# A change to a kernel

A Trainium2 kernel in raw Bass. Each change is traced through the code before it is run; then its result is given, and at the end why.

## The inputs

The reference program's inputs, by name, type and shape:

~~~text
x: float32 [64, 64, 1024]
itok_B_0_15: int32 [64]
itok_B_1_14: int32 [64]
L0_cond_weights: float32 [16, 64, 64]
L0_ffn_router_w: float32 [8, 1024]
L0_ffn_router_b: float32 [8]
L0_ffn_A: float32 [8, 16, 1024]
L0_ffn_Bm: float32 [8, 1024, 16]
L1_cond_weight: float32 [16, 1024, 1024]
L1_ffn_base_w: float32 [1024, 1024]
L1_ffn_base_b: float32 [1024]
L1_ffn_A: float32 [64, 1024]
L1_ffn_B: float32 [16, 1024, 64]
L1_ffn_router_w: float32 [16, 1024]
~~~

## The kernel

This version passes the check below. Parts that the changes do not touch are left out, as marked.

~~~python
from contextlib import ExitStack
import concourse.bass as bass
from concourse import mybir
F32 = mybir.dt.float32
F32R = mybir.dt.float32r
I32 = mybir.dt.int32
ALU = mybir.AluOpType
ACT = mybir.ActivationFunctionType
AX = mybir.AxisListType
P = 128
NB, C, D = 64, 64, 1024
KC = D // P
NW = 16
E0, R0 = 8, 16
E1, R1 = 16, 64
Z0 = E0 + E0 * R0
Z1 = R1 + E1
Z2 = 2 * R1 + E1
GB = 4
GR = GB * C
GT = GR // P
NG = NB // GB
RING = 4
PAIRS_MAX = (NB + NW) // 2
SLOTS = 2 * PAIRS_MAX + 16
LATE = 6
DUMMY = NB
BIG = 3.0e38
NT = NB // 2
TOK = NB * C
NX = 2 * TOK // P + E1
FIRST = 8
MIXED = 5
KEPT = FIRST + MIXED
HELD = 4
FAR = KEPT - HELD - 2
LAST = NT - KEPT
DRING = 4
FRING = 4
HRING = 8
HALF = D // 2
PARTS = 2 * KC
T_LOAD, T_STORE, T_ADAPTER = 0, SLOTS, 2 * SLOTS
T_START = T_ADAPTER + NW + 1
T_ODD = T_START + NW + 2
T_USED = T_ODD + NW + 1
T_PLAN = T_USED + 1
T_ALONE = T_PLAN + NW + 1
T_BATCH = T_ALONE + SLOTS // 2
T_END = T_BATCH + NB
# ... lines 51 to 54 left out
ORDER = [t for i in range(LAST + 1) for t in finishes(i)]
def mixed(s):
    return [(FIRST + n // 16, n % 16) for n in range(s * MIXED * 16 // NX, (s + 1) * MIXED * 16 // NX)]
class Chain:
    def __init__(self, engine, sem, value=0):
        self.engine, self.sem, self.value = engine, sem, value
    def __call__(self, instruction):
        instruction.then_inc(self.sem, 1)
        self.value = self.value + 1
        self.engine.wait_ge(self.sem, self.value)
def bcast(ap, axis, n):
    shape = list(ap.shape)
    shape.insert(axis, n)
    return ap.unsqueeze(axis).broadcast_to(shape)
def build(nc, xT, id0, id1, w0, p0T, rb0, b0T, w1T, baseT, q1T, bias1, out):
    acts = nc.dram_tensor("act_scratch", (2 * NB + SLOTS, P, KC * C), F32, kind="Internal").ap()
    x1s, yTs = acts[0:NB, :, :], acts[NB:2 * NB + SLOTS, :, :]
    rhs = nc.dram_tensor("rh_scratch", (NB + SLOTS, C, Z2), F32, kind="Internal").ap()
    dls = nc.dram_tensor("delta_scratch", (NX * P, D), F32, kind="Internal").ap()
    bas = nc.dram_tensor("base_scratch", (FAR, P, D), F32, kind="Internal").ap()
    ctx = ExitStack()
    with ctx:
        def sem(name):
            return ctx.enter_context(nc.semaphore(name))
        def sb(stack, name, shape, dt=F32):
            return stack.enter_context(nc.sbuf_tensor(name, shape, dt))
        with ExitStack() as s:
            ga = [sb(s, f"ga{i}", [P, D]) for i in range(FRING)]
            gb = [sb(s, f"gb{i}", [P, D]) for i in range(FRING)]
            fin = [sb(s, f"fin{i}", [P, D]) for i in range(FRING)]
            x1t = [sb(s, f"x1t{i}", [P, 2, KC, C]) for i in range(FRING)]
        w = sb(ctx, "w", [P, 2, KC, D], F32R)
        w_hi, w_lo = w[:, 0, :, :], w[:, 1, :, :]
        experts = w[:, :, :, :].rearrange("p a k d -> p (a k d)")
        ident = sb(ctx, "ident", [P, P])
        before = sb(ctx, "before", [P, P], F32R)
        ones = sb(ctx, "ones", [P, P], F32R)
        iota = sb(ctx, "iota", [P, P])
        table = sb(ctx, "table", [1, T_END], I32)
        ids0 = sb(ctx, "ids0", [1, NB], I32)
        bias = sb(ctx, "bias", [P, KC])
        desc0 = sb(ctx, "desc0", [P, GT, E0])
        desc1 = sb(ctx, "desc1", [P, E1])
        rbias = sb(ctx, "rbias", [P, E0])
        sm = sb(ctx, "sm", [P, 10, GT, E0])
        sv = sb(ctx, "sv", [P, 8, GT])
        tok = sb(ctx, "tok", [P, NT])
        gate = sb(ctx, "gate", [P, 2, NT])
        slots = sb(ctx, "slots", [P, 2 * NT], I32)
        rows = sb(ctx, "rows", [P, NX], I32)
        etab = sb(ctx, "etab", [1, NX], I32)
        with ExitStack() as s:
            xg = [sb(s, f"xg{i}", [P, KC, GR]) for i in range(RING)]
            x1g = [sb(s, "x1g0", [P, GB, KC, C])]
            p0 = sb(s, "p0", [P, KC, Z0])
            w0tab = sb(s, "w0tab", [P, NW * C])
            w0blk = [sb(s, f"w0blk{i}", [P, GT, P]) for i in range(2)]
            zsb = sb(s, "zsb", [P, GT, Z0])
            hw0 = sb(s, "hw0", [P, GT, E0 * R0])
            b0raw = sb(s, "b0raw", [P, D])
            q1raw = sb(s, "q1raw", [P, KC, Z1])
            idx = sb(s, "idx", [P, 1280])
        base_hi = sb(ctx, "base_hi", [P, KC, D], F32R)
        base_lo = sb(ctx, "base_lo", [P, KC, D], F32R)
# ... lines 119 to 124 left out
            held = [sb(s, f"held{i}", [P, D]) for i in range(HELD)]
            dl = [sb(s, f"dl{i}", [P, D]) for i in range(DRING)]
        raw = sb(ctx, "raw", [P, KC, D])
        xp_hi = sb(ctx, "xp_hi", [P, KC, P], F32R)
        xp_lo = sb(ctx, "xp_lo", [P, KC, P], F32R)
        xp = sb(ctx, "xp", [P, 2, 2, KC, C])
        with ExitStack() as s:
            x1g.append(sb(s, "x1g1", [P, GB, KC, C]))
        with ExitStack() as s:
            yp = sb(s, "yp", [P, D])
            yT = sb(s, "yT", [P, 2, KC, C])
        nat = [sb(ctx, f"nat{i}", [P, D]) for i in range(2)]
        with ExitStack() as s:
            b0_hi = sb(s, "b0_hi", [P, D], F32R)
            b0_lo = sb(s, "b0_lo", [P, D], F32R)
            h0_hi = sb(s, "h0_hi", [P, GR], F32R)
            h0_lo = sb(s, "h0_lo", [P, GR], F32R)
        with ExitStack() as s:
            yq_hi = sb(s, "yq_hi", [P, KC, P], F32R)
            yq_lo = sb(s, "yq_lo", [P, KC, P], F32R)
# ... lines 145 to 147 left out
            q2 = sb(s, "q2", [P, KC, 2 * Z1], F32R)
# ... lines 149 to 160 left out
        def kept_home(t):
            return held[t - FAR] if FAR <= t < FAR + HELD else nat[t % 2]
        psum = ctx.enter_context(nc.psum_tensor("psum", [P, 8 * 512], F32))
        def bank(i, n=1):
            return psum[:, i * 512:(i + n) * 512]
        z_ps = bank(0)[:, 0:GT * Z0].rearrange("p (m z) -> p m z", m=GT)
        yz_ps = bank(1)[:, 0:GT * Z0].rearrange("p (m z) -> p m z", m=GT)
        h0T_ps = bank(2)[:, 0:GR]
        rh_ps = bank(2)[:, 0:2 * Z1]
        def hwT_ps(m):
            return bank(2 + m % 2 * 5)[:, 0:2 * P].rearrange("p (a r) -> p a r", a=2)
        def turned(f, h):
            return bank((0, 1, 2, 7)[f % 2 * 2 + h])
        const_in = sem("const_in")
# ... lines 175 to 178 left out
        w0_in = sem("w0_in")
        xp_first = sem("xp_first")
        raw_in = [sem(f"raw_in{i}") for i in range(KC)]
        xg_in = [sem(f"xg_in{i}") for i in range(RING)]
        x1_out = [sem(f"x1_out{i}") for i in range(2)]
        iota_done = sem("iota_done")
        ident_done = sem("ident_done")
        index_chain = sem("index_chain")
        gate_chain = sem("gate_chain")
# ... lines 188 to 190 left out
        table_ready = sem("table_ready")
        const_split_hi = sem("const_split_hi")
# ... lines 193 to 197 left out
        yz_done = sem("yz_done")
        shift0 = sem("shift0")
        exp0 = sem("exp0")
        hw0_ready = sem("hw0_ready")
        h0T_done = sem("h0T_done")
        h0_hi_done = sem("h0_hi_done")
        h0_lo_done = sem("h0_lo_done")
        o_done = sem("o_done")
        x1_added = sem("x1_added")
        w_hi_done = sem("w_hi_done")
        w_lo_done = sem("w_lo_done")
# ... lines 209 to 302 left out
        id_row_i = idx[0:NW, 960:1024].bitcast(I32)
        hotT_f = idx[0:NW, 1024:1088]
        npw_f = idx[0:NW, 1088:1152]
        prefix_ps = bank(7)[0:NB, 0:16]
        npb_ps = bank(7)[0:NB, 16:32]
        npc_ps = bank(7)[0:NW, 32:33]
        nseq_ps = bank(7)[0:NW, 33:34]
        pos_ps = bank(7)[0:NB, 34:35]
        start_ps = bank(7)[0:NB, 35:35 + NW + 2]
        odd_ps = bank(7)[0:NB, 54:55]
        rows_ps = bank(7)[0:1, 64:64 + T_PLAN]
        assert 64 + T_PLAN <= 320 and 512 + T_END <= 956
        fill_ps = bank(7)[0:1, 320:320 + SLOTS]
        home_ps = bank(7)[0:NB, 416:416 + NW + 2]
        batch_ps = bank(7)[0:1, 440:440 + NB]
        block = ctx.enter_context(nc.Block())
        def w_used(e):
            return e.value_load(table[0:1, T_USED:T_USED + 1], min_val=1, max_val=NW)
        def start_of(e, u):
            return e.value_load(table[0:1, bass.ds(T_START + u, 1)], min_val=0, max_val=PAIRS_MAX)
        def xp_of(j, total, ks, b=slice(0, 2)):
            return xp[:, bass.ds(slot_of(j, total), 1), b, ks, :].rearrange("p a b i c -> p (a b) i c")
        def alone(e, j):
# ... lines 326 to 336 left out
        def _(sp):
            def load_x(g, slot):
                sp.dma_start(xg[slot][:, :, :], xT[bass.ds(g, 1), :, :, :].rearrange("g p i r -> p (g i) r")
                             ).then_inc(xg_in[slot], 16)
            for q in range(2):
                ks = slice(q * KC // 2, (q + 1) * KC // 2)
                sp.dma_start(p0[:, ks, :], p0T[:, ks, :]).then_inc(p0_in[q], 16)
                sp.dma_start(xg[0][:, ks, :], xT[0, :, ks, :]).then_inc(xg_first[q], 16)
            load_x(1, 1)
            sp.dma_start(b0raw[:, :], b0T).then_inc(b0_in, 16)
            for g in range(2, RING):
                load_x(g, g)
            sp.dma_start(q1raw[:, :, :], q1T).then_inc(const_in, 16)
            sp.dma_start(bias[:, :], bias1).then_inc(const_in, 16)
            def store_x(g, slot):
                sp.wait_ge(x1_added, 4 * g + 4)
                sp.dma_start(x1s[bass.ds(g * GB, GB), :, :].rearrange("b p (i c) -> p b i c", c=C),
                             x1g[slot % 2][:, :, :, :]).then_inc(x1_out[slot % 2], 16)
            with sp.Fori(0, NG // RING - 1) as t:
                g0 = t * RING
                for s in range(RING):
                    store_x(g0 + s, s)
                    load_x(g0 + s + RING, s)
            for s in range(RING):
                store_x(NG - RING + s, s)
            for s in range(2):
                sp.wait_ge(x1_out[s], 16 + 16 * (NG // 2))
            sp.wait_ge(table_ready, 1)
            used = w_used(sp)
            total = start_of(sp, used)
# ... lines 367 to 491 left out
        def _(pool):
# ... lines 493 to 497 left out
            pool.memset(x1g[0][0:1, 0, 0, 4:5], 0.0).then_inc(yp_dve, 1)
            pool.memset(x1g[0][0:1, 0, 0, 5:6], 0.0).then_inc(yq_lo_done, 1)
            pool.memset(x1g[0][0:1, 0, 0, 6:7], 0.0).then_inc(yT_ready, 1)
            pool.memset(x1g[0][0:1, 0, 0, 7:8], 0.0).then_inc(rh_done, 1)
            pool.memset(x1g[0][0:1, 0, 0, 8:9], 0.0).then_inc(rhl_ready, 1)
            pool.memset(x1g[0][0:1, 0, 0, 9:10], 0.0).then_inc(base_lo_done, 1)
            for s in range(2):
                pool.memset(x1g[s][0:1, 0, 0, 0:1], 0.0).then_inc(x1_out[s], 16)
            pool.memset(ident[:, :], 0.0).then_inc(ident_done, 1)
            pool.memset(xp[:, 0, 0, 0:2, :], 1.0).then_inc(ident_done, 1)
            pool.wait_ge(ident_done, 2)
            pool.affine_select(out=ident[:, :], in_=ident[:, :], compare_op=ALU.not_equal, fill=1.0,
                               base=0, pattern=[[-1, P]], channel_multiplier=1).then_inc(ident_done, 1)
            pool.affine_select(out=xp[:, 0, 1, 0:2, :].rearrange("p i c -> p (i c)"),
                               in_=xp[:, 0, 0, 0:2, :].rearrange("p i c -> p (i c)"), compare_op=ALU.is_gt, fill=0.0,
                               base=0, pattern=[[1, P]], channel_multiplier=-1).then_inc(ident_done, 1)
            for s in range(2):
                pool.memset(w0blk[s][:, :, :], 0.0).then_inc(blk_zero, 1)
            pool.wait_ge(blk_zero, 2)
            pool.wait_ge(w0_in, 16 * 3)
            def w0_block(g, slot):
                for m in range(GT):
                    for h in range(2):
                        a = pool.value_load(ids0[0:1, bass.ds(g * GB + m * 2 + h, 1)], min_val=0, max_val=NW - 1)
                        last = pool.tensor_copy(w0blk[slot][h * C:(h + 1) * C, m, h * C:(h + 1) * C],
                                                w0tab[h * C:(h + 1) * C, bass.ds(a * C, C)])
                        last.then_inc(blk_ready, 1)
            def w0_blocks(t):
                for s in range(2):
                    pool.wait_ge(yz_done, 2 * t + s - 1)
                    w0_block(2 * t + s, s)
            for g in range(RING):
                if g >= 2:
                    pool.wait_ge(yz_done, g - 1)
                w0_block(g, g % 2)
            pool.wait_ge(table_ready, 1)
            a0 = pool.value_load(table[0:1, T_ADAPTER:T_ADAPTER + 1], min_val=0, max_val=NW)
            for g in range(RING, NG):
                pool.wait_ge(yz_done, g - 1)
                w0_block(g, g % 2)
                if g - RING < KC:
                    i = g - RING
                    pool.dma_start(raw[:, i, :], w1T[bass.ds(a0, 1), i, :, :].rearrange("a p k -> p (a k)")
                                   ).then_inc(raw_in[i], 16)
            used = w_used(pool)
            total = start_of(pool, used)
            pool.wait_ge(const_split, 2)
            for h in range(2):
                b = pool.value_load(table[0:1, T_LOAD + h:T_LOAD + h + 1], min_val=0, max_val=NB - 1)
                for s in range(2):
                    pool.wait_ge(x1_out[s], (b // (2 * GB)) * 16 + 32)
                pool.dma_start(xp[:, bass.ds(slot_of(0, total), 1), h, :, :].rearrange("p a i c -> p (a i) c"),
                               x1s[bass.ds(b, 1), :, :].rearrange("b p (i c) -> p (b i) c", c=C)).then_inc(xp_first, 16)
            for s in range(2):
                pool.wait_ge(x1_out[s], 16 + 16 * (NG // 2))
            with pool.Fori(1, used + 1) as u:
                a = pool.value_load(table[0:1, bass.ds(T_ADAPTER + u, 1)], min_val=0, max_val=NW)
# ... lines 555 to 577 left out
        def _(act):
# ... lines 579 to 583 left out
            for h in range(2):
                act.dma_start(w0tab[h * C:(h + 1) * C, :], w0).then_inc(w0_in, 16)
            def w_high(i, n_in):
                act.wait_ge(raw_in[i], n_in)
                act.activation(w_hi[:, i, :], raw[:, i, :], ACT.Copy).then_inc(w_hi_done, 1)
            def z_copy(g):
                act.wait_ge(z_done, g + 1)
                act.activation(zsb[:, :, :], z_ps, ACT.Copy).then_inc(z_copied, 1)
            def group0(g, last=False):
                act.wait_ge(shift0, g + 1)
                act.activation(sm[:, 1, :, :], sm[:, 0, :, :], ACT.Exp).then_inc(exp0, 1)
                act.wait_ge(h0T_done, g + 1)
                act.activation(h0_hi[:, :], h0T_ps, ACT.Copy).then_inc(h0_hi_done, 1)
                if not last:
                    z_copy(g + 1)
            z_copy(0)
            act.wait_ge(b0_in, 16)
            act.activation(b0_hi[:, :], b0raw[:, :], ACT.Copy).then_inc(const_split_hi, 1)
            group0(0)
            act.wait_ge(const_in, 16 * 2)
            act.activation(q2[:, :, 0:Z1], q1raw[:, :, :], ACT.Copy).then_inc(const_split_hi, 1)
            with act.Fori(1, NG - KC - 1) as g:
                group0(g)
            for g in range(NG - KC - 1, NG):
                if g < NG - 1:
                    w_high(g - (NG - KC - 1), 16)
                group0(g, last=g == NG - 1)
            def x_high(j, half):
                ks = slice(half * KC // 2, (half + 1) * KC // 2)
                if isinstance(j, int):
                    act.wait_ge(xp_first, 32)
                else:
                    act.wait_ge(xp_in, 32 * j)
                act.activation(xp_hi[:, ks, :].rearrange("p i (b c) -> p b i c", b=2), xp_of(j, total, ks),
                               ACT.Copy).then_inc(xp_hi_done, 1)
            def y_copy(j, alone):
                act.wait_ge(yT_done, 2 * j + 2)
# ... lines 621 to 768 left out
        def _(dve):
# ... lines 770 to 814 left out
            def index_3():
                dve.wait_ge(idx_pe, 3)
                link(dve.tensor_copy(pos_b, pos_ps))
                link(ts(tmp_f[:, 0:NW + 2], iota_f[0:NB, 0:NW + 2], pos_b, None, ALU.is_equal))
                link(tt(tmp_f[:, 32:32 + NW + 2], home_ps, tmp_f[:, 0:NW + 2], ALU.mult))
                link(dve.reduce_sum(home_f, tmp_f[:, 32:32 + NW + 2], AX.X))
                link(tt(home_f, home_f, q_f, ALU.add))
                link(ts(home_hot_f, iota_f[0:NB, 0:NB], home_f, None, ALU.is_equal))
                link(tt(tmp_f[:, 0:NW + 2], start_ps, tmp_f[:, 0:NW + 2], ALU.mult))
                link(dve.reduce_sum(first_f, tmp_f[:, 0:NW + 2], AX.X))
                link(dve.scalar_tensor_tensor(out=slot_f, in0=first_f, scalar=2.0, in1=q_f,
                                              op0=ALU.mult, op1=ALU.add))
                link(ts(later_f, q_f, 0.0, None, ALU.is_gt))
                link(tt(later_f, odd_ps, later_f, ALU.mult))
                link(tt(slot_f, slot_f, later_f, ALU.add))
                ts(m_f, iota_f[0:NB, 0:SLOTS], slot_f, None, ALU.is_equal).then_inc(idx_dve, 1)
            def index_4():
                dve.wait_ge(idx_pe, 4)
                link(dve.tensor_copy(rows_f[:, 0:T_PLAN], rows_ps))
                plan = rows_f[:, T_PLAN:T_ALONE]
                for more, value in ((rows_f[:, T_ODD:T_USED], rows_f[:, T_START + 1:T_ODD]),
                                    (plan, rows_f[:, T_START:T_ODD - 1])):
                    link(dve.scalar_tensor_tensor(out=plan, in0=more, scalar=64.0, in1=value,
                                                  op0=ALU.mult, op1=ALU.add))
                link(ts(last_f, iota_f[0:1, 1:NW + 2], rows_f[:, T_USED:T_PLAN], 8192.0, ALU.is_equal, ALU.mult))
                link(tt(plan, plan, last_f, ALU.add))
                link(ts(rows_f[:, T_ADAPTER:T_START], rows_f[:, T_ADAPTER:T_START], float(NW), None, ALU.add))
                link(ts(slot_iota, iota_f[0:1, 0:SLOTS], float(NB), None, ALU.add))
                link(ts(m_f[0:1, :], fill_ps, -1.0, 1.0, ALU.mult, ALU.add))
                link(tt(slot_iota, slot_iota, m_f[0:1, :], ALU.mult))
                link(tt(rows_f[:, T_STORE:T_ADAPTER], rows_f[:, T_STORE:T_ADAPTER], slot_iota, ALU.add))
                link(tt(rows_f[:, T_ALONE:T_BATCH], m_f[0:1, 1:SLOTS:2], m_f[0:1, 0:SLOTS:2], ALU.subtract))
                link(dve.tensor_copy(rows_f[:, T_BATCH:T_END], batch_ps))
                link(ts(total_f, rows_f[:, T_ODD - 1:T_ODD], 2.0, None, ALU.mult))
                link(ts(slot_iota, iota_f[0:1, 0:SLOTS], total_f, None, ALU.subtract))
                link(ts(m_f[0:1, :], slot_iota, 0.0, None, ALU.is_ge))
                link(ts(slot_iota, slot_iota, float(NB), None, ALU.add))
                link(tt(slot_iota, slot_iota, m_f[0:1, :], ALU.mult))
                link(tt(rows_f[:, T_LOAD:T_STORE], rows_f[:, T_LOAD:T_STORE], slot_iota, ALU.add))
                dve.tensor_copy(table[0:1, :], rows_f).then_inc(table_ready, 1)
            def second_layer_constants():
                link(ts(desc1[:, :], iota_f[:, 0:E1], -1.0, float(E1), ALU.mult, ALU.add))
                link(dve.tensor_copy(iota[:, :], iota_i))
                link(ts(tok[:, :], iota_f[:, 0:NT], float(P), part_f, ALU.mult, ALU.add))
                link(ts(tok[:, :], tok[:, :], 1.0, None, ALU.add))
                dve.wait_ge(ident_done, 4)
                link(dve.tensor_copy(ones[:, :], xp[:, 0, 0, 0:2, :].rearrange("p i c -> p (i c)")))
                link(dve.tensor_copy(before[:, :], xp[:, 0, 1, 0:2, :].rearrange("p i c -> p (i c)")))
                tt(q2[:, :, Z1:2 * Z1], q1raw[:, :, :], q2[:, :, 0:Z1].bitcast(F32), ALU.subtract
                   ).then_inc(const_split, 1)
            def gates(link, n, desc, shift_sem, exp_sem, turn, eps):
                T = sm[:, :, :, 0:n]
                mx, k1, k2, m2, s, r, zz = (sv[:, i, :] for i in range(7))
                lg, sh, e, oh1, sh2, c, oh2, em, w = (T[:, i] for i in (2, 0, 1, 3, 4, 5, 6, 7, 8))
                link(dve.reduce_max(mx, lg, AX.X))
                tt(sh, lg, bcast(mx, 2, n), ALU.subtract).then_inc(shift_sem, 1)
                dve.wait_ge(shift_sem, turn)
                link(dve.scalar_tensor_tensor(out=c, in0=sh, scalar=0.0, in1=desc[:, :, :], op0=ALU.is_equal, op1=ALU.mult))
# ... lines 873 to 887 left out
                link(dve.reciprocal(r, s))
                link(dve.scalar_tensor_tensor(out=w, in0=em, scalar=0.5, in1=bcast(r, 2, n), op0=ALU.mult, op1=ALU.mult))
                return w
            CH0 = 16
            def gates0(g):
                ln = Chain(dve, gate_chain, g * CH0)
                dve.wait_ge(yz_done, g + 1)
                ln(tt(sm[:, 2, :, 0:E0], yz_ps[:, :, 0:E0], bcast(rbias[:, :], 1, GT), ALU.add))
                w = gates(ln, E0, desc0, shift0, exp0, g + 1, None)
                assert not isinstance(g, int) or ln.value == (g + 1) * CH0
                for m in range(GT):
                    tt(hw0[:, m, :].rearrange("p (e r) -> p e r", e=E0),
                       yz_ps[:, m, E0:Z0].rearrange("p (e r) -> p e r", e=E0),
                       bcast(w[:, m, :], 2, R0), ALU.mult).then_inc(hw0_ready, 1)
            def hidden_low(g):
                dve.wait_ge(h0_hi_done, g + 1)
                tt(h0_lo[:, :], h0T_ps, h0_hi[:, :].bitcast(F32), ALU.subtract).then_inc(h0_lo_done, 1)
            def add_x(g, slot, part):
                if part == 0:
                    dve.wait_ge(x1_out[slot % 2], (g - slot % 2) * 8 + 16)
                for q in (2 * part, 2 * part + 1):
                    dve.wait_ge(o_done, 4 * g + q + 1)
                    ks = slice(2 * q, 2 * q + 2)
                    tt(x1g[slot % 2][:, :, ks, :].rearrange("p b i c -> p i b c"),
                       bank(3 + q).rearrange("p (i b c) -> p i b c", i=2, b=GB),
                       xg[slot][:, ks, :].rearrange("p i (b c) -> p i b c", b=GB), ALU.add).then_inc(x1_added, 1)
            def step0(g, slot):
                gates0(g + 1)
                add_x(g, slot, 0)
                hidden_low(g + 1)
                add_x(g, slot, 1)
            index_0()
            for m in range(GT):
                link(ts(desc0[:, m, :], iota_f[:, 0:E0], -1.0, float(E0), ALU.mult, ALU.add))
            index_1()
            index_2()
            dve.wait_ge(rbias_in, 16)
            gates0(0)
            dve.wait_ge(const_split_hi, 1)
            tt(b0_lo[:, :], b0raw[:, :], b0_hi[:, :].bitcast(F32), ALU.subtract).then_inc(const_split, 1)
            hidden_low(0)
            index_3()
            for s in range(RING):
                step0(s, s)
                if s == 0:
                    index_4()
            dve.wait_ge(const_split_hi, 2)
            second_layer_constants()
            for g in range(RING, NG - KC - 1):
                step0(g, g % RING)
            def w_low(n, i):
                dve.wait_ge(w_hi_done, n * KC + i + 1)
                tt(w_lo[:, i, :], raw[:, i, :], w_hi[:, i, :].bitcast(F32), ALU.subtract).then_inc(w_lo_done, 1)
            for i in range(KC):
                step0(NG - KC - 1 + i, (NG - KC - 1 + i) % RING)
                w_low(0, i)
            for part in range(2):
                add_x(NG - 1, RING - 1, part)
            def x_low(j, half, one):
                ks = slice(half * KC // 2, (half + 1) * KC // 2)
                with dve.If(one > 0):
                    dve.wait_ge(xp_hi_done, 2 * j + half + 1)
                    tt(xp_hi[:, ks, C:P], xp_of(j, total, ks, slice(0, 1)).rearrange("p b i c -> p (b i) c"),
                       xp_hi[:, ks, 0:C].bitcast(F32),
                       ALU.subtract).then_inc(xp_lo_done, 1)
                with dve.Else():
                    dve.wait_ge(xp_hi_done, 2 * j + half + 1)
# ... lines 955 to 1232 left out
        def _(pe):
            mm = pe.matmul
            def index_sums(n):
                pe.wait_ge(idx_dve, n)
                if n == 1:
                    last = mm(prefix_ps, before_f, hot_f, start=True, stop=True)
                elif n == 2:
                    mm(npb_ps, ones_f, hot_even_f, start=True, stop=True)
                    mm(npc_ps, hot_f, even_f, start=True, stop=True)
                    last = mm(nseq_ps, hot_f, ones_f[:, 0:1], start=True, stop=True)
                elif n == 3:
                    mm(pos_ps, hotT_f, pos_f, start=True, stop=True)
                    mm(start_ps, npw_f, g_f, start=True, stop=True)
                    mm(odd_ps, hotT_f, odd_f, start=True, stop=True)
                    last = mm(home_ps, nsw_f, g_f, start=True, stop=True)
                else:
                    mm(rows_ps[:, T_LOAD:T_STORE], part_f[0:NB, :], m_f, start=True, stop=True)
                    mm(rows_ps[:, T_STORE:T_ADAPTER], home_f, m_f, start=True, stop=True)
                    mm(rows_ps[:, T_ADAPTER:T_START], part16_f, r_f, start=True, stop=True)
                    mm(rows_ps[:, T_START:T_ODD], np_f, g_f, start=True, stop=True)
                    mm(rows_ps[:, T_ODD:T_USED], odd_f, r_f, start=True, stop=True)
                    mm(rows_ps[:, T_USED:T_PLAN], used_f, ones_f[0:NW, 0:1], start=True, stop=True)
                    mm(fill_ps, ones_f[:, 0:1], m_f, start=True, stop=True)
                    last = mm(batch_ps, part_f[0:NB, :], home_hot_f, start=True, stop=True)
                last.then_inc(idx_pe, 1)
            def split_product(out, a_hi, a_lo, b_hi, b_lo, start, stop):
                mm(out, a_hi, b_hi, start=start, stop=False, skip_group_check=True)
                mm(out, a_hi, b_lo, start=False, stop=False, skip_group_check=True)
                return mm(out, a_lo, b_hi, start=False, stop=stop, skip_group_check=True)
            def z_of(g, slot, m):
                if m == 0:
                    pe.wait_ge(xg_in[slot], (g + RING - slot) * (16 // RING) if slot else g * (16 // RING))
                    pe.wait_ge(z_copied, g)
                for i in range(KC):
                    last = mm(z_ps[:, m, :], xg[slot][:, i, m * P:(m + 1) * P], p0[:, i, :],
                              start=i == 0, stop=i == KC - 1)
                if m == GT - 1:
                    last.then_inc(z_done, 1)
            def first_z(q):
                pe.wait_ge(p0_in[q], 16)
                pe.wait_ge(xg_first[q], 16)
                for i in range(q * KC // 2, (q + 1) * KC // 2):
                    for m in range(GT):
                        last = mm(z_ps[:, m, :], xg[0][:, i, m * P:(m + 1) * P], p0[:, i, :],
                                  start=i == 0 and m == 0, stop=i == KC - 1, skip_group_check=True)
                if q == 1:
                    last.then_inc(z_done, 1)
            def y_of(g, slot):
                pe.wait_ge(z_copied, g + 1)
                pe.wait_ge(blk_ready, 4 * g + 4)
                if not (isinstance(g, int) and g == 0):
                    pe.wait_ge(hw0_ready, 2 * g)
                for m in range(GT):
                    last = mm(yz_ps[:, m, :], w0blk[slot % 2][:, m, :], zsb[:, m, :], start=True, stop=True)
                last.then_inc(yz_done, 1)
            def group0(g, slot, last_group=False):
                if not last_group:
                    z_of(g + 1, (slot + 1) % RING, 0)
                pe.wait_ge(hw0_ready, 2 * g + 2)
                if not (isinstance(g, int) and g == 0):
                    pe.wait_ge(h0_lo_done, g)
                for m in range(GT):
                    last = pe.transpose(h0T_ps[:, m * P:(m + 1) * P], hw0[:, m, :], ident[:, :])
                last.then_inc(h0T_done, 1)
                if not last_group:
                    z_of(g + 1, (slot + 1) % RING, 1)
                if isinstance(g, int) and g == 0:
                    pe.wait_ge(const_split, 1)
                pe.wait_ge(h0_lo_done, g + 1)
                for q in range(4):
                    if not (isinstance(g, int) and g == 0):
                        pe.wait_ge(x1_added, 4 * g + q - 3)
                    for i in (2 * q, 2 * q + 1):
                        o = bank(3 + q)[:, (i % 2) * GR:(i % 2 + 1) * GR]
                        last = split_product(o, b0_hi[:, i * P:(i + 1) * P], b0_lo[:, i * P:(i + 1) * P],
                                             h0_hi[:, :], h0_lo[:, :], i % 2 == 0, i % 2 == 1)
                    last.then_inc(o_done, 1)
                    if q == 0 and not last_group:
                        y_of(g + 1, slot + 1)
            index_sums(1)
            index_sums(2)
            first_z(0)
            first_z(1)
            index_sums(3)
            y_of(0, 0)
            pe.wait_ge(ident_done, 2)
            for s in range(RING):
                group0(s, s)
                if s == 0:
                    index_sums(4)
            with pe.Fori(1, NG // RING - 1) as t:
                g0 = t * RING
                for s in range(RING):
                    group0(g0 + s, s)
            for s in range(RING):
                group0(NG - RING + s, s, last_group=s == RING - 1)
            pe.wait_ge(table_ready, 1)
            def turn(v):
                pe.wait_ge(yp_act, v + 1)
# ... lines 1332 to 1474 left out
def kernel(**inputs):
# ... lines 1476 to 1497 left out
    for name, array in arrays.items():
        array = np.ascontiguousarray(array)
        feeds[name] = array
        args.append(nc.dram_tensor(name, array.shape, mybir.dt.from_np(array.dtype), kind="ExternalInput").ap())
    out = nc.dram_tensor("out", (NB, P, KC * C), F32, kind="ExternalOutput").ap()
# ... lines 1503 to 1506 left out
~~~

## The check

Each version is built for the chip and then run in the instruction-level simulator with its race detector on. The run must end, and the outputs must be finite and agree with the reference within bounds. A version can fail by a data race, a semaphore race, a deadlock, NaN or inf, wrong values, a read of memory that it has not written, or a refusal by the build. The simulator fills memory that was never written with NaN and refuses most reads of bytes that still belong to an earlier tile.

## Change 1, to the kernel above

~~~diff
--- before.py
+++ after.py
@@ -20,7 +20,9 @@
 GR = GB * C
 GT = GR // P
 NG = NB // GB
-RING = 4
+XRING = 6
+NS = NG // 2
+GS = 2 * GT
 PAIRS_MAX = (NB + NW) // 2
 SLOTS = 2 * PAIRS_MAX + 16
 LATE = 6
@@ -83,6 +85,9 @@
             gb = [sb(s, f"gb{i}", [P, D]) for i in range(FRING)]
             fin = [sb(s, f"fin{i}", [P, D]) for i in range(FRING)]
             x1t = [sb(s, f"x1t{i}", [P, 2, KC, C]) for i in range(FRING)]
+        with ExitStack() as s:
+            sb(s, "w_front", [P, (2 * KC - 1) * D])
+            q1raw = sb(s, "q1raw", [P, KC, Z1])
         w = sb(ctx, "w", [P, 2, KC, D], F32R)
         w_hi, w_lo = w[:, 0, :, :], w[:, 1, :, :]
         experts = w[:, :, :, :].rearrange("p a k d -> p (a k d)")
@@ -93,26 +98,26 @@
         table = sb(ctx, "table", [1, T_END], I32)
         ids0 = sb(ctx, "ids0", [1, NB], I32)
         bias = sb(ctx, "bias", [P, KC])
-        desc0 = sb(ctx, "desc0", [P, GT, E0])
+        desc0 = sb(ctx, "desc0", [P, GS, E0])
         desc1 = sb(ctx, "desc1", [P, E1])
         rbias = sb(ctx, "rbias", [P, E0])
-        sm = sb(ctx, "sm", [P, 10, GT, E0])
-        sv = sb(ctx, "sv", [P, 8, GT])
+        sv = sb(ctx, "sv", [P, 7, GS])
         tok = sb(ctx, "tok", [P, NT])
+        with ExitStack() as s:
+            sm = sb(s, "sm", [P, 9, GS, E0])
         gate = sb(ctx, "gate", [P, 2, NT])
         slots = sb(ctx, "slots", [P, 2 * NT], I32)
         rows = sb(ctx, "rows", [P, NX], I32)
         etab = sb(ctx, "etab", [1, NX], I32)
         with ExitStack() as s:
-            xg = [sb(s, f"xg{i}", [P, KC, GR]) for i in range(RING)]
+            xg = [sb(s, f"xg{i}", [P, KC, GR]) for i in range(XRING - 2)]
             x1g = [sb(s, "x1g0", [P, GB, KC, C])]
             p0 = sb(s, "p0", [P, KC, Z0])
             w0tab = sb(s, "w0tab", [P, NW * C])
             w0blk = [sb(s, f"w0blk{i}", [P, GT, P]) for i in range(2)]
             zsb = sb(s, "zsb", [P, GT, Z0])
-            hw0 = sb(s, "hw0", [P, GT, E0 * R0])
+            hw0 = sb(s, "hw0", [P, GS, E0 * R0])
             b0raw = sb(s, "b0raw", [P, D])
-            q1raw = sb(s, "q1raw", [P, KC, Z1])
             idx = sb(s, "idx", [P, 1280])
         base_hi = sb(ctx, "base_hi", [P, KC, D], F32R)
         base_lo = sb(ctx, "base_lo", [P, KC, D], F32R)
@@ -125,8 +130,12 @@
             held = [sb(s, f"held{i}", [P, D]) for i in range(HELD)]
             dl = [sb(s, f"dl{i}", [P, D]) for i in range(DRING)]
         raw = sb(ctx, "raw", [P, KC, D])
+        with ExitStack() as s:
+            xg.append(sb(s, "xg4", [P, KC, GR]))
         xp_hi = sb(ctx, "xp_hi", [P, KC, P], F32R)
         xp_lo = sb(ctx, "xp_lo", [P, KC, P], F32R)
+        with ExitStack() as s:
+            xg.append(sb(s, "xg5", [P, KC, GR]))
         xp = sb(ctx, "xp", [P, 2, 2, KC, C])
         with ExitStack() as s:
             x1g.append(sb(s, "x1g1", [P, GB, KC, C]))
@@ -137,8 +146,8 @@
         with ExitStack() as s:
             b0_hi = sb(s, "b0_hi", [P, D], F32R)
             b0_lo = sb(s, "b0_lo", [P, D], F32R)
-            h0_hi = sb(s, "h0_hi", [P, GR], F32R)
-            h0_lo = sb(s, "h0_lo", [P, GR], F32R)
+            h0_hi = sb(s, "h0_hi", [P, 2 * GR], F32R)
+            h0_lo = sb(s, "h0_lo", [P, 2 * GR], F32R)
         with ExitStack() as s:
             yq_hi = sb(s, "yq_hi", [P, KC, P], F32R)
             yq_lo = sb(s, "yq_lo", [P, KC, P], F32R)
@@ -164,8 +173,8 @@
         def bank(i, n=1):
             return psum[:, i * 512:(i + n) * 512]
         z_ps = bank(0)[:, 0:GT * Z0].rearrange("p (m z) -> p m z", m=GT)
-        yz_ps = bank(1)[:, 0:GT * Z0].rearrange("p (m z) -> p m z", m=GT)
-        h0T_ps = bank(2)[:, 0:GR]
+        yz_ps = [bank(b)[:, 0:GT * Z0].rearrange("p (m z) -> p m z", m=GT) for b in (1, 7)]
+        h0T_ps = bank(2)
         rh_ps = bank(2)[:, 0:2 * Z1]
         def hwT_ps(m):
             return bank(2 + m % 2 * 5)[:, 0:2 * P].rearrange("p (a r) -> p a r", a=2)
@@ -179,7 +188,7 @@
         w0_in = sem("w0_in")
         xp_first = sem("xp_first")
         raw_in = [sem(f"raw_in{i}") for i in range(KC)]
-        xg_in = [sem(f"xg_in{i}") for i in range(RING)]
+        xg_in = [sem(f"xg_in{i}") for i in range(XRING)]
         x1_out = [sem(f"x1_out{i}") for i in range(2)]
         iota_done = sem("iota_done")
         ident_done = sem("ident_done")
@@ -303,18 +312,18 @@
         id_row_i = idx[0:NW, 960:1024].bitcast(I32)
         hotT_f = idx[0:NW, 1024:1088]
         npw_f = idx[0:NW, 1088:1152]
-        prefix_ps = bank(7)[0:NB, 0:16]
-        npb_ps = bank(7)[0:NB, 16:32]
-        npc_ps = bank(7)[0:NW, 32:33]
-        nseq_ps = bank(7)[0:NW, 33:34]
-        pos_ps = bank(7)[0:NB, 34:35]
-        start_ps = bank(7)[0:NB, 35:35 + NW + 2]
-        odd_ps = bank(7)[0:NB, 54:55]
-        rows_ps = bank(7)[0:1, 64:64 + T_PLAN]
+        prefix_ps = bank(6)[0:NB, 0:16]
+        npb_ps = bank(6)[0:NB, 16:32]
+        npc_ps = bank(6)[0:NW, 32:33]
+        nseq_ps = bank(6)[0:NW, 33:34]
+        pos_ps = bank(6)[0:NB, 34:35]
+        start_ps = bank(6)[0:NB, 35:35 + NW + 2]
+        odd_ps = bank(6)[0:NB, 54:55]
+        rows_ps = bank(6)[0:1, 64:64 + T_PLAN]
         assert 64 + T_PLAN <= 320 and 512 + T_END <= 956
-        fill_ps = bank(7)[0:1, 320:320 + SLOTS]
-        home_ps = bank(7)[0:NB, 416:416 + NW + 2]
-        batch_ps = bank(7)[0:1, 440:440 + NB]
+        fill_ps = bank(6)[0:1, 320:320 + SLOTS]
+        home_ps = bank(6)[0:NB, 416:416 + NW + 2]
+        batch_ps = bank(6)[0:1, 440:440 + NB]
         block = ctx.enter_context(nc.Block())
         def w_used(e):
             return e.value_load(table[0:1, T_USED:T_USED + 1], min_val=1, max_val=NW)
@@ -344,21 +353,20 @@
                 sp.dma_start(xg[0][:, ks, :], xT[0, :, ks, :]).then_inc(xg_first[q], 16)
             load_x(1, 1)
             sp.dma_start(b0raw[:, :], b0T).then_inc(b0_in, 16)
-            for g in range(2, RING):
+            for g in range(2, 4):
                 load_x(g, g)
             sp.dma_start(q1raw[:, :, :], q1T).then_inc(const_in, 16)
             sp.dma_start(bias[:, :], bias1).then_inc(const_in, 16)
-            def store_x(g, slot):
+            for g in range(4, XRING):
+                load_x(g, g)
+            def store_x(g):
                 sp.wait_ge(x1_added, 4 * g + 4)
-                sp.dma_start(x1s[bass.ds(g * GB, GB), :, :].rearrange("b p (i c) -> p b i c", c=C),
-                             x1g[slot % 2][:, :, :, :]).then_inc(x1_out[slot % 2], 16)
-            with sp.Fori(0, NG // RING - 1) as t:
-                g0 = t * RING
-                for s in range(RING):
-                    store_x(g0 + s, s)
-                    load_x(g0 + s + RING, s)
-            for s in range(RING):
-                store_x(NG - RING + s, s)
+                sp.dma_start(x1s[g * GB:(g + 1) * GB, :, :].rearrange("b p (i c) -> p b i c", c=C),
+                             x1g[g % 2][:, :, :, :]).then_inc(x1_out[g % 2], 16)
+            for g in range(NG):
+                store_x(g)
+                if g + XRING < NG:
+                    load_x(g + XRING, g % XRING)
             for s in range(2):
                 sp.wait_ge(x1_out[s], 16 + 16 * (NG // 2))
             sp.wait_ge(table_ready, 1)
@@ -504,12 +512,12 @@
             for s in range(2):
                 pool.memset(x1g[s][0:1, 0, 0, 0:1], 0.0).then_inc(x1_out[s], 16)
             pool.memset(ident[:, :], 0.0).then_inc(ident_done, 1)
-            pool.memset(xp[:, 0, 0, 0:2, :], 1.0).then_inc(ident_done, 1)
+            pool.memset(raw[:, KC - 1, 0:P], 1.0).then_inc(ident_done, 1)
             pool.wait_ge(ident_done, 2)
             pool.affine_select(out=ident[:, :], in_=ident[:, :], compare_op=ALU.not_equal, fill=1.0,
                                base=0, pattern=[[-1, P]], channel_multiplier=1).then_inc(ident_done, 1)
-            pool.affine_select(out=xp[:, 0, 1, 0:2, :].rearrange("p i c -> p (i c)"),
-                               in_=xp[:, 0, 0, 0:2, :].rearrange("p i c -> p (i c)"), compare_op=ALU.is_gt, fill=0.0,
+            pool.affine_select(out=raw[:, KC - 1, P:2 * P],
+                               in_=raw[:, KC - 1, 0:P], compare_op=ALU.is_gt, fill=0.0,
                                base=0, pattern=[[1, P]], channel_multiplier=-1).then_inc(ident_done, 1)
             for s in range(2):
                 pool.memset(w0blk[s][:, :, :], 0.0).then_inc(blk_zero, 1)
@@ -526,22 +534,23 @@
                 for s in range(2):
                     pool.wait_ge(yz_done, 2 * t + s - 1)
                     w0_block(2 * t + s, s)
-            for g in range(RING):
+            for g in range(4):
                 if g >= 2:
                     pool.wait_ge(yz_done, g - 1)
                 w0_block(g, g % 2)
             pool.wait_ge(table_ready, 1)
             a0 = pool.value_load(table[0:1, T_ADAPTER:T_ADAPTER + 1], min_val=0, max_val=NW)
-            for g in range(RING, NG):
+            for g in range(4, NG):
                 pool.wait_ge(yz_done, g - 1)
                 w0_block(g, g % 2)
-                if g - RING < KC:
-                    i = g - RING
+                if g - 4 < KC:
+                    i = g - 4
                     pool.dma_start(raw[:, i, :], w1T[bass.ds(a0, 1), i, :, :].rearrange("a p k -> p (a k)")
                                    ).then_inc(raw_in[i], 16)
             used = w_used(pool)
             total = start_of(pool, used)
             pool.wait_ge(const_split, 2)
+            pool.wait_ge(x1_added, 4 * (2 * XRING))
             for h in range(2):
                 b = pool.value_load(table[0:1, T_LOAD + h:T_LOAD + h + 1], min_val=0, max_val=NB - 1)
                 for s in range(2):
@@ -589,25 +598,25 @@
             def z_copy(g):
                 act.wait_ge(z_done, g + 1)
                 act.activation(zsb[:, :, :], z_ps, ACT.Copy).then_inc(z_copied, 1)
-            def group0(g, last=False):
-                act.wait_ge(shift0, g + 1)
+            def two_groups(n):
+                act.wait_ge(shift0, n + 1)
                 act.activation(sm[:, 1, :, :], sm[:, 0, :, :], ACT.Exp).then_inc(exp0, 1)
-                act.wait_ge(h0T_done, g + 1)
+                act.wait_ge(h0T_done, n + 1)
                 act.activation(h0_hi[:, :], h0T_ps, ACT.Copy).then_inc(h0_hi_done, 1)
-                if not last:
-                    z_copy(g + 1)
+                if n < NS - 1:
+                    for k in range(2):
+                        z_copy(2 * n + 2 + k)
+                        if NS - 5 <= n:
+                            w_high(2 * (n - NS + 5) + k, 16)
             z_copy(0)
+            z_copy(1)
             act.wait_ge(b0_in, 16)
             act.activation(b0_hi[:, :], b0raw[:, :], ACT.Copy).then_inc(const_split_hi, 1)
-            group0(0)
-            act.wait_ge(const_in, 16 * 2)
-            act.activation(q2[:, :, 0:Z1], q1raw[:, :, :], ACT.Copy).then_inc(const_split_hi, 1)
-            with act.Fori(1, NG - KC - 1) as g:
-                group0(g)
-            for g in range(NG - KC - 1, NG):
-                if g < NG - 1:
-                    w_high(g - (NG - KC - 1), 16)
-                group0(g, last=g == NG - 1)
+            for n in range(NS):
+                two_groups(n)
+                if n == 0:
+                    act.wait_ge(const_in, 16 * 2)
+                    act.activation(q2[:, :, 0:Z1], q1raw[:, :, :], ACT.Copy).then_inc(const_split_hi, 1)
             def x_high(j, half):
                 ks = slice(half * KC // 2, (half + 1) * KC // 2)
                 if isinstance(j, int):
@@ -858,8 +867,8 @@
                 link(ts(tok[:, :], iota_f[:, 0:NT], float(P), part_f, ALU.mult, ALU.add))
                 link(ts(tok[:, :], tok[:, :], 1.0, None, ALU.add))
                 dve.wait_ge(ident_done, 4)
-                link(dve.tensor_copy(ones[:, :], xp[:, 0, 0, 0:2, :].rearrange("p i c -> p (i c)")))
-                link(dve.tensor_copy(before[:, :], xp[:, 0, 1, 0:2, :].rearrange("p i c -> p (i c)")))
+                link(dve.tensor_copy(ones[:, :], raw[:, KC - 1, 0:P]))
+                link(dve.tensor_copy(before[:, :], raw[:, KC - 1, P:2 * P]))
                 tt(q2[:, :, Z1:2 * Z1], q1raw[:, :, :], q2[:, :, 0:Z1].bitcast(F32), ALU.subtract
                    ).then_inc(const_split, 1)
             def gates(link, n, desc, shift_sem, exp_sem, turn, eps):
@@ -888,61 +897,61 @@
                 link(dve.reciprocal(r, s))
                 link(dve.scalar_tensor_tensor(out=w, in0=em, scalar=0.5, in1=bcast(r, 2, n), op0=ALU.mult, op1=ALU.mult))
                 return w
-            CH0 = 16
-            def gates0(g):
-                ln = Chain(dve, gate_chain, g * CH0)
-                dve.wait_ge(yz_done, g + 1)
-                ln(tt(sm[:, 2, :, 0:E0], yz_ps[:, :, 0:E0], bcast(rbias[:, :], 1, GT), ALU.add))
-                w = gates(ln, E0, desc0, shift0, exp0, g + 1, None)
-                assert not isinstance(g, int) or ln.value == (g + 1) * CH0
-                for m in range(GT):
+            CH0 = 17
+            def gates0(n):
+                ln = Chain(dve, gate_chain, n * CH0)
+                dve.wait_ge(yz_done, 2 * n + 2)
+                for k in range(2):
+                    ln(tt(sm[:, 2, k * GT:(k + 1) * GT, 0:E0], yz_ps[k][:, :, 0:E0], bcast(rbias[:, :], 1, GT), ALU.add))
+                w = gates(ln, E0, desc0, shift0, exp0, n + 1, None)
+                assert ln.value == (n + 1) * CH0
+                for m in range(GS):
                     tt(hw0[:, m, :].rearrange("p (e r) -> p e r", e=E0),
-                       yz_ps[:, m, E0:Z0].rearrange("p (e r) -> p e r", e=E0),
+                       yz_ps[m // GT][:, m % GT, E0:Z0].rearrange("p (e r) -> p e r", e=E0),
                        bcast(w[:, m, :], 2, R0), ALU.mult).then_inc(hw0_ready, 1)
-            def hidden_low(g):
-                dve.wait_ge(h0_hi_done, g + 1)
+            def hidden_low(n):
+                dve.wait_ge(h0_hi_done, n + 1)
                 tt(h0_lo[:, :], h0T_ps, h0_hi[:, :].bitcast(F32), ALU.subtract).then_inc(h0_lo_done, 1)
-            def add_x(g, slot, part):
+            def add_x(g, part):
+                x = xg[g % XRING]
                 if part == 0:
-                    dve.wait_ge(x1_out[slot % 2], (g - slot % 2) * 8 + 16)
+                    dve.wait_ge(x1_out[g % 2], (g - g % 2) * 8 + 16)
                 for q in (2 * part, 2 * part + 1):
                     dve.wait_ge(o_done, 4 * g + q + 1)
                     ks = slice(2 * q, 2 * q + 2)
-                    tt(x1g[slot % 2][:, :, ks, :].rearrange("p b i c -> p i b c"),
+                    tt(x1g[g % 2][:, :, ks, :].rearrange("p b i c -> p i b c"),
                        bank(3 + q).rearrange("p (i b c) -> p i b c", i=2, b=GB),
-                       xg[slot][:, ks, :].rearrange("p i (b c) -> p i b c", b=GB), ALU.add).then_inc(x1_added, 1)
-            def step0(g, slot):
-                gates0(g + 1)
-                add_x(g, slot, 0)
-                hidden_low(g + 1)
-                add_x(g, slot, 1)
+                       x[:, ks, :].rearrange("p i (b c) -> p i b c", b=GB), ALU.add).then_inc(x1_added, 1)
+            def w_low(n, i):
+                dve.wait_ge(w_hi_done, n * KC + i + 1)
+                tt(w_lo[:, i, :], raw[:, i, :], w_hi[:, i, :].bitcast(F32), ALU.subtract).then_inc(w_lo_done, 1)
             index_0()
-            for m in range(GT):
+            for m in range(GS):
                 link(ts(desc0[:, m, :], iota_f[:, 0:E0], -1.0, float(E0), ALU.mult, ALU.add))
             index_1()
             index_2()
+            index_3()
+            index_4()
             dve.wait_ge(rbias_in, 16)
             gates0(0)
             dve.wait_ge(const_split_hi, 1)
             tt(b0_lo[:, :], b0raw[:, :], b0_hi[:, :].bitcast(F32), ALU.subtract).then_inc(const_split, 1)
-            hidden_low(0)
-            index_3()
-            for s in range(RING):
-                step0(s, s)
-                if s == 0:
-                    index_4()
-            dve.wait_ge(const_split_hi, 2)
-            second_layer_constants()
-            for g in range(RING, NG - KC - 1):
-                step0(g, g % RING)
-            def w_low(n, i):
-                dve.wait_ge(w_hi_done, n * KC + i + 1)
-                tt(w_lo[:, i, :], raw[:, i, :], w_hi[:, i, :].bitcast(F32), ALU.subtract).then_inc(w_lo_done, 1)
-            for i in range(KC):
-                step0(NG - KC - 1 + i, (NG - KC - 1 + i) % RING)
-                w_low(0, i)
-            for part in range(2):
-                add_x(NG - 1, RING - 1, part)
+            for n in range(NS):
+                hidden_low(n)
+                if n > 0:
+                    add_x(2 * n - 1, 1)
+                add_x(2 * n, 0)
+                add_x(2 * n, 1)
+                if n == 1:
+                    dve.wait_ge(const_split_hi, 2)
+                    second_layer_constants()
+                for i in (2 * (n - NS + 5) - 1, 2 * (n - NS + 5)):
+                    if 0 <= i < KC:
+                        w_low(0, i)
+                if n < NS - 1:
+                    gates0(n + 1)
+                add_x(2 * n + 1, 0)
+            add_x(NG - 1, 1)
             def x_low(j, half, one):
                 ks = slice(half * KC // 2, (half + 1) * KC // 2)
                 with dve.If(one > 0):
@@ -1259,9 +1268,10 @@
                 mm(out, a_hi, b_hi, start=start, stop=False, skip_group_check=True)
                 mm(out, a_hi, b_lo, start=False, stop=False, skip_group_check=True)
                 return mm(out, a_lo, b_hi, start=False, stop=stop, skip_group_check=True)
-            def z_of(g, slot, m):
+            def z_of(g, m):
+                slot = g % XRING
                 if m == 0:
-                    pe.wait_ge(xg_in[slot], (g + RING - slot) * (16 // RING) if slot else g * (16 // RING))
+                    pe.wait_ge(xg_in[slot], g // XRING * 16 + (16 if slot else 0))
                     pe.wait_ge(z_copied, g)
                 for i in range(KC):
                     last = mm(z_ps[:, m, :], xg[slot][:, i, m * P:(m + 1) * P], p0[:, i, :],
@@ -1277,55 +1287,61 @@
                                   start=i == 0 and m == 0, stop=i == KC - 1, skip_group_check=True)
                 if q == 1:
                     last.then_inc(z_done, 1)
-            def y_of(g, slot):
+            def y_of(g):
                 pe.wait_ge(z_copied, g + 1)
                 pe.wait_ge(blk_ready, 4 * g + 4)
-                if not (isinstance(g, int) and g == 0):
-                    pe.wait_ge(hw0_ready, 2 * g)
+                if g >= 2:
+                    pe.wait_ge(hw0_ready, GS * (g // 2))
                 for m in range(GT):
-                    last = mm(yz_ps[:, m, :], w0blk[slot % 2][:, m, :], zsb[:, m, :], start=True, stop=True)
+                    last = mm(yz_ps[g % 2][:, m, :], w0blk[g % 2][:, m, :], zsb[:, m, :], start=True, stop=True)
                 last.then_inc(yz_done, 1)
-            def group0(g, slot, last_group=False):
-                if not last_group:
-                    z_of(g + 1, (slot + 1) % RING, 0)
-                pe.wait_ge(hw0_ready, 2 * g + 2)
-                if not (isinstance(g, int) and g == 0):
-                    pe.wait_ge(h0_lo_done, g)
-                for m in range(GT):
+            def expand(g):
+                for q in range(4):
+                    if g > 0:
+                        pe.wait_ge(x1_added, 4 * g + q - 3)
+                    elif q == 3:
+                        pe.wait_ge(table_ready, 1)
+                    for i in (2 * q, 2 * q + 1):
+                        o = bank(3 + q)[:, (i % 2) * GR:(i % 2 + 1) * GR]
+                        hs = slice(g % 2 * GR, (g % 2 + 1) * GR)
+                        last = split_product(o, b0_hi[:, i * P:(i + 1) * P], b0_lo[:, i * P:(i + 1) * P],
+                                             h0_hi[:, hs], h0_lo[:, hs], i % 2 == 0, i % 2 == 1)
+                    last.then_inc(o_done, 1)
+                    if q == 0 and g + 2 < NG:
+                        y_of(g + 2)
+            def two_groups(n):
+                pe.wait_ge(hw0_ready, GS * (n + 1))
+                if n > 0:
+                    pe.wait_ge(h0_lo_done, n)
+                for m in range(GS):
                     last = pe.transpose(h0T_ps[:, m * P:(m + 1) * P], hw0[:, m, :], ident[:, :])
                 last.then_inc(h0T_done, 1)
-                if not last_group:
-                    z_of(g + 1, (slot + 1) % RING, 1)
-                if isinstance(g, int) and g == 0:
+                if n < NS - 1:
+                    z_of(2 * n + 2, 1)
+                if n == 0:
                     pe.wait_ge(const_split, 1)
-                pe.wait_ge(h0_lo_done, g + 1)
-                for q in range(4):
-                    if not (isinstance(g, int) and g == 0):
-                        pe.wait_ge(x1_added, 4 * g + q - 3)
-                    for i in (2 * q, 2 * q + 1):
-                        o = bank(3 + q)[:, (i % 2) * GR:(i % 2 + 1) * GR]
-                        last = split_product(o, b0_hi[:, i * P:(i + 1) * P], b0_lo[:, i * P:(i + 1) * P],
-                                             h0_hi[:, :], h0_lo[:, :], i % 2 == 0, i % 2 == 1)
-                    last.then_inc(o_done, 1)
-                    if q == 0 and not last_group:
-                        y_of(g + 1, slot + 1)
+                pe.wait_ge(h0_lo_done, n + 1)
+                expand(2 * n)
+                if n < NS - 1:
+                    z_of(2 * n + 3, 0)
+                    z_of(2 * n + 3, 1)
+                expand(2 * n + 1)
+                if n < NS - 2:
+                    z_of(2 * n + 4, 0)
             index_sums(1)
             index_sums(2)
             first_z(0)
             first_z(1)
             index_sums(3)
-            y_of(0, 0)
+            z_of(1, 0)
+            y_of(0)
+            z_of(1, 1)
+            index_sums(4)
+            y_of(1)
+            z_of(2, 0)
             pe.wait_ge(ident_done, 2)
-            for s in range(RING):
-                group0(s, s)
-                if s == 0:
-                    index_sums(4)
-            with pe.Fori(1, NG // RING - 1) as t:
-                g0 = t * RING
-                for s in range(RING):
-                    group0(g0 + s, s)
-            for s in range(RING):
-                group0(NG - RING + s, s, last_group=s == RING - 1)
+            for n in range(NS):
+                two_groups(n)
             pe.wait_ge(table_ready, 1)
             def turn(v):
                 pe.wait_ge(yp_act, v + 1)
~~~

### Trace

1. Hunks in order.
   - Constants: `RING` becomes `XRING = 6`, `NS = 8`, `GS = 4`.
   - Layout: `q1raw` moves behind `w_front` over `w`. `desc0`, `sv`, `sm` are resized, with `sm` in its own stack. `hw0` and `h0_hi/lo` grow. `xg4` and `xg5` lie over the `xp_hi/xp_lo` and `xp` addresses.
   - PSUM: `yz_ps` uses banks 1 and 7, `h0T_ps` takes all of bank 2, and index results move from bank 7 to bank 6.
   - SP: six-slot loads, stores unrolled.
   - Pool: the ones and triangle go to `raw[:, 7, 0:256]`; a wait on `x1_added` 48 is new.
   - ACT, DVE, PE: gates and hidden values are handled two groups at a time, `CH0` is 17, `index_3` and `index_4` come earlier, and the PE order is new.

2. Layout, `q1raw`. `w_front` is 15*1024*4 = 61440 bytes; `q1raw` is 8*80*4 = 2560, so it covers bytes 61440 to 64000 of `w`, inside `w_lo[:, 7, :]`. Does `w_low(0, 7)` destroy it early? The pairs `(2*(n-3)-1, 2*(n-3))` give i=0 at n=3, 1,2 at n=4, 3,4 at n=5, 5,6 at n=6 and 7 at n=7. The DVE reads `q1raw` at n=1, after `const_split_hi` 2 covered the ACT read. `w_hi` ends at 32768. The bytes are free when overwritten.

3. Layout, `sm`. 9*4*8*4 = 1152 bytes. The next four are `gate` 256, `slots` 256, `rows` 320 and `etab` 320, also 1152. `gates` uses planes 0 to 8 and `sv` rows 0 to 6, which fits. The first writers of `gate`, `slots`, `rows` and `etab` are left out; printed layer-one code writes none of them.

4. Layout, `h0`. It was 1024+1024 bytes after 8192 bytes of `b0_hi/lo`; now it ends at 12288. The stack that follows puts `yq_hi/lo` in 8192 bytes, then unseen lines 145 to 147, then `q2`, which is written during layer one. Does `h0_lo` reach `q2`? The deciding allocation is left out, so this stays an open risk with no printed fault.

5. Layout, `xg4` and `xg5`, 8192 bytes each. `xp_hi + xp_lo` is 4096+4096 and `xp` is 8192, so both fit exactly. Slot 5 serves groups 5 and 11; slot 4 serves 4 and 10. Pool writes `xp` after `x1_added` 48 = 4*12, when `add_x(11, 1)` has read slot 5. PE read it in `z_of(11)` earlier still, ahead of the `o_done` that add waited for. ACT overwrites `xp_hi` only after `xp_first`, hence later. The big overlay stack adds 1024 for `hw0` and loses 2560 for `q1raw`, so it shrinks.

6. `raw[:, 7, 0:256]`. Pool fills it and DVE copies it after `ident_done` 4, at n=1. Pool's load of `raw[7]` happens at g=11 behind `yz_done` 10. `y_of(9)` is in `expand(7)`, inside `two_groups(3)`, which waited `h0_lo_done` 4, and that follows the linked copies of n=1. The constants are consumed first. For `ident`, PE waits only `ident_done` 2, but `y_of(0)` already waited `blk_ready` 4, later on Pool than the `ident` select. Pool program order does not bar other cores, yet each semaphore counts completion over all eight, and a core takes its shares in turn, so the select is complete by then.

7. Loads. `z_of` waits `g // 6 * 16 + (16 if slot else 0)`: g=1 gives 16, g=7 32, g=13 48; slot 0 at g=6 gives 16, at g=12 32. Each slot's loads make exactly these sums, since group 0 uses `xg_first`. A reload follows `store_x(g)`, which waited `x1_added` 4g+4, so the old contents have been read. Final `x1_out` is 16+8*16 = 144, matching the SP wait.

8. `zsb` has one buffer and ACT now runs `z_copy(1)` early. Can it overwrite group 0 before `y_of(0)` reads it? PE issues `z_of(1,0)`, `y_of(0)`, `z_of(1,1)`. `z_done` 2 comes from the last, and matmuls complete in program order as the Trainium skill's TensorE page states, so no. In the middle, `expand(2n)` holds `y_of(2n+2)`, then comes `z_of(2n+3,1)`; `y_of(2n+3)` precedes `z_of(2n+4,1)`. Bank 0 is guarded by `z_copied` g at m=0.

9. Banks 1 and 7. `gates0(n)` waits `yz_done` 2n+2. `y_of(2)` and `y_of(3)` wait `hw0_ready` 4; `y_of(14)` waits 28 = 4*7, covering gates of n=6. No PE write meets a DVE read. `w0blk`: Pool waits `yz_done` g-1, so `y_of(g-2)` is over.

10. Bank 6 index results against `expand(0)`. At q=3 PE has `pe.wait_ge(table_ready, 1)`, and `table_ready` rises after `index_4` finished its linked reads. The startup cycle: DVE `index_3` needs `idx_pe` 3, issued before `z_of(1,0)`. `index_4` needs `index_sums(4)`, whose preceding `y_of(0)` needs only ACT and Pool. `gates0(0)` needs `y_of(1)` after that. It proceeds.

11. Bank 2 and `h0`. Four transposes fill 512 columns after `h0_lo_done` n, when ACT and DVE are finished. `h0_hi` is rewritten after `h0T_done` n+1, later in PE order than `expand(2n-1)`. `hw0` is rewritten after `hidden_low(n)`, which follows the transposes. `hs` selects 0:256 or 256:512 by parity.

12. Steady dependencies, n=4. `hidden_low(4)` needs transposes after `expand(7)`, whose q=3 needs `x1_added` 28, given by `add_x(6,1)` at n=3. `add_x(7,1)` then gives 32. `expand(8)` q=0 asks 29 and q=3 asks 32. `gates0(5)` waits `yz_done` 10+2 = 12: `y_of(11)` in `expand(9)` q=0, needing `x1_added` 33, the first add of group 8, already issued. ACT holds `w_high(2)` after `z_copy(10)`; `raw_in[2]` needs `yz_done` 5. `z_copy(10)` needs `z_of(10,1)`, right after the transposes, so `w_low(0,2)` at n=4 is not circular. Last: n=7 has only `w_low(0,7)`, supplied by ACT at n=6; then `add_x(15,0)` and `add_x(15,1)`.

13. Chain and shapes. One extra add makes 17 links, as `CH0` and the assert say. The total on `gate_chain` becomes 136 instead of 256; any later user is left out and no printed one exists. `bcast` gives [P,2,8] against `yz_ps[k][:, :, 0:E0]`. Each new `tt` has one PSUM input, legal for VectorE.

14. Weighing. No printed wait is short, circular or missing. The riskiest visible new access is `xg5` over `xp`, closed by `pool.wait_ge(x1_added, 4 * (2 * XRING))`. What could still fail rests on unseen lines: `q2` beside the larger `h0_lo`, and the writers over `sm`. The forecast is that the version passes.

Verdict before the run: it passes the check (chance of passing: 75 in 100).

### Result

The version passed the check. It also gave the right result on a Trainium2 chip.

## Why change 1 passed

A near version failed with a data race:

~~~text
RaceCondition: Single-core race (core 0)
WRITE(xg5) without proper synchronization with prior op WRITE(x1g1) which is Pool instruction #18, but this WRITE is only synchronized with Pool instructions through #4. The current op is SDMA packets on HWDGE queue of SP (qSPDynamicHW) engines 0,1,2,3,4,5,6,7,8,9,10,11,12,13,14,15 (#11 on engine 0).
Prior Instruction I-2693 :  PL Memset out=[dt.float32@x1g1_set:[[2048, 1], [1, 1]]] mode=Const constant=0  update:S[x1_out1]+=16
[cut]
~~~

From that version to this one (the hunks that bear on the fault; 4 others are left out):

~~~diff
--- before.py
+++ after.py
@@ -86,4 +86,7 @@
             fin = [sb(s, f"fin{i}", [P, D]) for i in range(FRING)]
             x1t = [sb(s, f"x1t{i}", [P, 2, KC, C]) for i in range(FRING)]
+        with ExitStack() as s:
+            sb(s, "w_front", [P, (2 * KC - 1) * D])
+            q1raw = sb(s, "q1raw", [P, KC, Z1])
         w = sb(ctx, "w", [P, 2, KC, D], F32R)
         w_hi, w_lo = w[:, 0, :, :], w[:, 1, :, :]
@@ -132,6 +135,7 @@
         xp_hi = sb(ctx, "xp_hi", [P, KC, P], F32R)
         xp_lo = sb(ctx, "xp_lo", [P, KC, P], F32R)
+        with ExitStack() as s:
+            xg.append(sb(s, "xg5", [P, KC, GR]))
         xp = sb(ctx, "xp", [P, 2, 2, KC, C])
-        q1raw = xp[:, 1, :, :, :].rearrange("p b i c -> p (b i c)")[:, 0:KC * Z1].rearrange("p (i z) -> p i z", z=Z1)
         with ExitStack() as s:
             x1g.append(sb(s, "x1g1", [P, GB, KC, C]))
@@ -139,6 +143,4 @@
             yp = sb(s, "yp", [P, D])
             yT = sb(s, "yT", [P, 2, KC, C])
-        with ExitStack() as s:
-            xg.append(sb(s, "xg5", [P, KC, GR]))
         nat = [sb(ctx, f"nat{i}", [P, D]) for i in range(2)]
         with ExitStack() as s:
@@ -511,10 +513,10 @@
                 pool.memset(x1g[s][0:1, 0, 0, 0:1], 0.0).then_inc(x1_out[s], 16)
             pool.memset(ident[:, :], 0.0).then_inc(ident_done, 1)
-            pool.memset(xp[:, 0, 0, 0:2, :], 1.0).then_inc(ident_done, 1)
+            pool.memset(raw[:, KC - 1, 0:P], 1.0).then_inc(ident_done, 1)
             pool.wait_ge(ident_done, 2)
             pool.affine_select(out=ident[:, :], in_=ident[:, :], compare_op=ALU.not_equal, fill=1.0,
                                base=0, pattern=[[-1, P]], channel_multiplier=1).then_inc(ident_done, 1)
-            pool.affine_select(out=xp[:, 0, 1, 0:2, :].rearrange("p i c -> p (i c)"),
-                               in_=xp[:, 0, 0, 0:2, :].rearrange("p i c -> p (i c)"), compare_op=ALU.is_gt, fill=0.0,
+            pool.affine_select(out=raw[:, KC - 1, P:2 * P],
+                               in_=raw[:, KC - 1, 0:P], compare_op=ALU.is_gt, fill=0.0,
                                base=0, pattern=[[1, P]], channel_multiplier=-1).then_inc(ident_done, 1)
             for s in range(2):
@@ -549,4 +551,5 @@
             total = start_of(pool, used)
             pool.wait_ge(const_split, 2)
+            pool.wait_ge(x1_added, 4 * (2 * XRING))
             for h in range(2):
                 b = pool.value_load(table[0:1, T_LOAD + h:T_LOAD + h + 1], min_val=0, max_val=NB - 1)
~~~

The easiest place to break is the early load of `xg5`: `for g in range(4, XRING): load_x(g, g)` has no wait, so its bytes must have no other user at the start. In the near version `xg5` had its own stack after the `x1g1` and `yp`/`yT` stacks and before `nat`. Each of those stacks had closed, so `xg5` began where `x1g1` began, and both are 8192 bytes. The message fits: the SP DMA writes `xg5`, Pool's memset of `x1g1` (I-2693) is #18, and the DMA is ordered with Pool only through #4. Past that race, `add_x(1)` would write `x1g[1]` over group 5's input before `z_of(5)` (not run).

Now the stack with `xg5` stands before `xp = sb(ctx, "xp", ...)`. It shares the 8192 bytes of `xp`, and `x1g1` lies after them. That needs `xp` idle in layer one, so the ones and triangle went to `raw[:, KC - 1, ...]` and `q1raw` behind `w_front`. It also needs `pool.wait_ge(x1_added, 4 * (2 * XRING))`: 48 adds end group 11, the last in slot 5, before Pool's DMA fills `xp`. The rule, that writes to shared bytes need an ordering, comes from the message; the addresses come from the order of the stacks in the code.

The trace in hindsight. Step 5 decided it: `xg5` fits `xp` exactly (8192 bytes), slot 5 serves groups 5 and 11, and 48 = 4*12 frees it. It did not name `x1g1` or ask what precedes the unwaited first load, which is the pair in the near version's message; step 6 covered the constants' new home without linking it to that load. Steps 3, 4 and 13 left open the writers over `sm`, `q2` beside the larger `h0_lo`, and later users of `gate_chain`; all rested on left-out lines. The simulator pass settles them for the checker, and the separate correct chip run shows a right result there, without proving each ordering.

To carry over. When a prefetch buffer is laid over others by closing allocation stacks, list every buffer that shares any of its bytes, and check that its first, unwaited DMA meets no early memset and that the next owner waits for the last reader.
